# A change to a kernel

A Trainium2 kernel in raw Bass. Each change is traced through the code before it is run; then its result is given, and at the end why.

## The inputs

The reference program's inputs, by name, type and shape:

~~~text
L0_attn_X: float32 [8, 512, 256]
L0_attn_Wq: float32 [256, 1024]
L0_attn_Wk: float32 [256, 256]
L0_attn_Wv: float32 [256, 256]
L0_attn_Wpost: float32 [1024, 256]
L0_ffn_gate_w: float32 [64, 256]
L0_ffn_gate_bias: float32 [64]
L0_ffn_w_gate: float32 [64, 256, 128]
L0_ffn_w_up: float32 [64, 256, 128]
L0_ffn_w_down: float32 [64, 128, 256]
L1_attn_ln_g: float32 [256]
L1_attn_ln_b: float32 [256]
L1_attn_W_in: float32 [1024, 256]
L1_attn_W_x: float32 [96, 512]
L1_attn_W_dt: float32 [512, 64]
L1_attn_b_dt: float32 [512]
L1_attn_W_out: float32 [256, 512]
L1_attn_conv_w: float32 [512, 1, 4]
L1_attn_conv_b: float32 [512]
L1_attn_A_log: float32 [512, 16]
L1_attn_D_param: float32 [512]
L1_attn_alpha: float32 [1]
L1_ffn_W_in: float32 [2040, 256]
L1_ffn_b_in: float32 [2040]
L1_ffn_W_out: float32 [256, 2040]
~~~

## The kernel

This version passes the check below. Parts that the changes do not touch are left out, as marked.

~~~python
import concourse.bass as bass
from concourse import mybir
from contextlib import ExitStack
import numpy as np
NB, SEQ, DM = 8, 512, 256
P = 128
TILES = SEQ // P
NT = NB * TILES
KC = DM // P
HEADS, GROUPS, HD = 16, 4, 64
HPG = HEADS // GROUPS
EXPERTS, EG, TOPG, TOPK, CAP = 64, 8, 4, 8, 256
# ... lines 13 to 15 left out
DI, DS, DTR, DCONV = 512, 16, 64, 4
CB = DI // P
TREES, DEPTH = 8, 7
NODES = 2 ** (DEPTH + 1) - 1
INNER = 2 ** DEPTH - 1
HALF_STATES = DS // 2
# ... lines 22 to 30 stand in the diff
LAG_SCAN, LAG_C, LAG_ADD, LAG_S = 2, 3, 4, 5
ARENA = 20992
FIRST_AHEAD, ATTENTION_PER_ROUTING = 1, 0.6
SECOND_AHEAD, ATTENTION_PER_EXPERTS, WEIGHTS_PER_EXPERTS, ATTENTION_PER_COMBINE = 45, 0.25, 0.6, 0.6
# ... lines 35 to 37 left out
class Gate:
    def __init__(self, engine):
        self.engine, self.seen = engine, {}
    def wait_ge(self, sem, value):
        if value > self.seen.get(sem.name, 0):
            self.engine.wait_ge(sem, value)
            self.seen[sem.name] = value
class Parts:
# ... lines 46 to 50 left out
    def att_v(self, b, i): pass
    def att_lead(self, b, j): pass
    def att_step(self, b, n): pass
    def att_post(self, b, i): pass
    def att_s(self, b, i): pass
# ... lines 56 to 88 left out
ATT_STEPS = HEADS * TILES
SSM_STEPS = 2 * CB * HALF_STATES
def in_order(E):
    def attention(b):
        E.att_begin(b)
        yield 2.0
# ... lines 95 to 104 stand in the diff
            E.att_post(b, i)
            yield 3.5
            E.att_s(b, i)
    def routing(part):
        for j in range(8):
            E.route(part, j)
            yield 2.2
    def weights(part):
        E.weigh(part, -1)
        yield 2.2
        for k in range(TOPK):
            E.weigh(part, k)
# ... lines 117 to 183 left out
        for _ in g:
# ... lines 185 to 216 left out
    for _ in range(FIRST_AHEAD):
        next(first)
    for part in range(PARTS):
# ... lines 220 to 224 left out
    for _ in range(SECOND_AHEAD):
# ... lines 226 to 242 left out
def build_program(nc, X, Wq, Wk, Wv, Wpost, gateT, gate_bias, w_gate, w_up, w_down, ln_gb, WinT, WxT, WdtT,
# ... lines 244 to 246 left out
    ALU, ACT, AX = mybir.AluOpType, mybir.ActivationFunctionType, mybir.AxisListType
    ctx = ExitStack()
    def sem(name):
        return ctx.enter_context(nc.semaphore(name))
    def sems(name, n):
        return [sem(f"{name}{i}") for i in range(n)]
    def sb(name, shape, dt=fp32):
        return ctx.enter_context(nc.sbuf_tensor(name, shape, dt))
# ... lines 255 to 257 left out
    ident = sb("ident", [P, P])
    tri_sb, ones_sb = sb("tri_sb", [P, P], bf16), sb("ones_sb", [P, P], bf16)
    path_sb = sb("path_sb", [P, 2 * P], bf16)
    need_sb = sb("need_sb", [P, 2])
    ffn_b_sb = sb("ffn_b_sb", [P, 2 * TREES])
    ln_gb_sb = sb("ln_gb_sb", [P, 2, KC])
    chan_sb = sb("chan_sb", [P, CB, DCONV + 3])
    A_sb = sb("A_sb", [P, CB, DS])
    alpha_sb = sb("alpha_sb", [P, 1])
    mhalf = sb("mhalf", [P, 1])
    Wq_sb = sb("Wq_sb", [P, KC, HEADS * HD])
    Wk_sb = sb("Wk_sb", [P, KC, GROUPS * 2 * HD])
    Wv_sb = sb("Wv_sb", [P, KC, GROUPS * HD])
    Wpost_sb = sb("Wpost_sb", [P, HEADS // 2, DM])
    WinT_sb = sb("WinT_sb", [P, KC, 2 * DI])
    WxT_sb = sb("WxT_sb", [P, CB, DTR + 2 * DS])
    WdtT_sb = sb("WdtT_sb", [DTR, DI])
    WoutT_sb = sb("WoutT_sb", [P, CB, DM])
    stats0 = sb("stats0", [P, NT, 2])
    slot_idx = sb("slot_idx", [P, NT, TOPK], i32)
# ... lines 278 to 290 stand in the diff
    xn1 = sb("xn1", [P, TILES, DM])
    bst, bag = sb("bst", [P, TILES, 6]), sb("bag", [P, TILES, 2])
    rst = sb("rst", [P, TILES])
    g1 = sb("g1", [P, 2, TILES, DM])
    lnm = sb("lnm", [P, 2, 4, TILES])
    tree_in = [v.rearrange("p (b c) -> p b c", c=P) for v in (V_sb[:, 0, :], V_sb[:, 1, :], xaT[:, 0, 0:DM], xaT[:, 0, DM:SEQ])]
    tree_out = [V_sb[:, 2, :], V_sb[:, 3, :], xaT[:, 1, 0:DM], xaT[:, 1, DM:SEQ]]
    arena = sb("arena", [P, ARENA])
    at = [0]
    def part_of_arena(name, *dims, base=None):
        n = int(np.prod(dims))
        if base is not None:
            at[0] = base
        v = arena[:, at[0]:at[0] + n]
        if len(dims) == 2:
            v = v.rearrange("p (a b) -> p a b", b=dims[1])
        elif len(dims) == 3:
            v = v.rearrange("p (a b c) -> p a b c", b=dims[1], c=dims[2])
        at[0] += n
# ... lines 310 to 343 left out
    bank = [ctx.enter_context(nc.psum_tensor(f"bank{i}", [P, SEQ], fp32)) for i in range(8)]
    PROBT, AV, PROJ = 3, 4, 5
    MA, MB = 6, 7
# ... lines 347 to 349 left out
    def wide(src, dims):
        return bass.AP(src.tensor, src.offset, [list(src.ap[0])] + [list(d) for d in dims])
# ... lines 352 to 354 left out
    w_first, w_small, w_att, w_ssm, zeroed = sem("w_first"), sem("w_small"), sem("w_att"), sem("w_ssm"), sem("zeroed")
    pool_const, dve_zero, dve_tri, dve_path, a_exp, a_ok = (sem(n) for n in ("pool_const", "dve_zero", "dve_tri", "dve_path", "a_exp", "a_ok"))
# ... lines 357 to 359 left out
    dve_stats, pool_rsqrt = sem("dve_stats"), sem("pool_rsqrt")
    def stats_first(b):
        return b
    def stats_x1(b):
        return NB + 2 * b
    def stats_ssm(b):
# ... lines 366 to 375 stand in the diff
    xe_in, we_in, y_out = sems("xe_in", RING_E), sems("we_in", RING_E), sems("y_out", 2)
    exp_turn, exp_xT, exp_wide, exp_gated, exp_hidden, exp_narrow, exp_y = (sem("exp_" + n) for n in (
        "turn", "xT", "wide", "gated", "hidden", "narrow", "y"))
    x_cmb, gathered, stored = sems("x_cmb", 2), sems("gathered", RING_ROWS), sems("stored", 2)
    rows_zero, cmb_acc, cmb_silu, cmb_gate, cmb_x1, x1_norm = (sem(n) for n in ("rows_zero", "cmb_acc", "cmb_silu", "cmb_gate", "cmb_x1", "x1_norm"))
    tree_in_w, tree_out_w = sems("tree_in_w", 2), sems("tree_out_w", 2)
    (tree_tr, tree_xT, tree_logit, tree_act, tree_dec, tree_path, tree_mask, tree_proj, tree_oT, tree_turn, tree_g1) = (sem("tree_" + n) for n in (
        "tr", "xT", "logit", "act", "dec", "path", "mask", "proj", "oT", "turn", "g1"))
    bc_in = sems("bc_in", HALF_STATES)
    (bc_out, ssm_norm, ssm_tr, ssm_h, ssm_in, ssm_conv, ssm_xs, ssm_xdmm, ssm_xd, ssm_dtmm, ssm_abs, ssm_max, ssm_skip, ssm_soft, ssm_dt, ssm_u,
     ssm_decay, ssm_input, ssm_scan, ssm_c_pool, ssm_c_dve, ssm_pair, ssm_sum, ssm_y, ssm_resmm, ssm_res, ssm_gated, ssm_outmm, ssm_fin) = (
# ... lines 387 to 395 stand in the diff
        return b >= NB - 2
    def sums_before(b):
        return sum(SSM_STEPS if tensor_idle(i) else SSM_STEPS // 2 for i in range(b))
    def c_dve_before(b):
# ... lines 400 to 413 stand in the diff
        w = Gate(sp)
        def load_x(b):
            sp.dma_start(xn_all[:, b * TILES:(b + 1) * TILES, :], X[b].rearrange("(t p) d -> p t d", p=P)).then_inc(x_in[b], 16)
        class Sync(Parts):
# ... lines 418 to 431 left out
            def att_begin(self, b):
                if b >= 2:
                    w.wait_ge(cmb_x1, TILES * (b - 1))
                sp.dma_start(s_sb[:, b % 2], X[b].rearrange("(t p) d -> p t d", p=P)).then_inc(x_att[b % 2], 16)
            def fetch(self, n):
# ... lines 437 to 441 left out
                for j, src in enumerate((w_gate[n], w_up[n])):
                    sp.dma_start(we[:, r, j, :].rearrange("p (c i) -> p c i", c=KC), src.rearrange("(c p) i -> p c i", p=P)).then_inc(we_in[r], 16)
# ... lines 444 to 449 left out
                    self.fetch(n + RING_E - LAG_NARROW)
            def cmb_begin(self, b):
                w.wait_ge(stored[b % 2], 16 * (b // 2))
# ... lines 453 to 459 stand in the diff
                    w.wait_ge(tree_logit, 2 * (b * TREES + r - 1))
                else:
                    w.wait_ge(tree_proj, 2 * (b * TREES + r - 1))
                for half, m in enumerate((INNER, P)):
                    k, lo = 2 * (r % 2) + half, r * NODES + half * INNER
                    if kind == "in":
# ... lines 466 to 513 left out
    def _(act):
        w = Gate(act)
        class Scalar(Parts):
            def loads(self):
                for c in range(KC):
                    for half in range(2):
                        dst = Wk_sb[:, c, :].rearrange("p (g t d) -> p g t d", t=2, d=HD)[:, :, half, :]
                        act.dma_start(dst, Wk[c * P:(c + 1) * P, :].rearrange("p (g d) -> p g d", d=HD)).then_inc(w_att, 16)
                for dst, src in ((Wq_sb, Wq), (Wv_sb, Wv), (Wpost_sb, Wpost)):
                    act.dma_start(dst[:, :, :], src.rearrange("(c p) n -> p c n", p=P)).then_inc(w_att, 16)
            def first(self, b):
                for c in range(KC):
                    w.wait_ge(first_tr, 2 * b + c + 1)
                    w.wait_ge(first_logits, b - 1)
                    act.copy(xT_first[b % 2][:, c, :], bank[c + 2 * (b % 2)][:, :]).then_inc(first_xT, 1)
# ... lines 529 to 534 left out
            def a_const(self):
                w.wait_ge(w_small, W_SMALL)
                act.activation(A_sb[:, :, :], A_sb[:, :, :], ACT.Exp).then_inc(a_exp, 1)
            def att_begin(self, b):
# ... lines 539 to 545 stand in the diff
            def att_v(self, b, i):
# ... lines 547 to 598 stand in the diff
                    w.wait_ge(exp_wide, n + 1)
                    w.wait_ge(exp_hidden, n - 1)
                    act.activation(sg[:, n % 2, :], bank[MB][:, 0:CAP], ACT.Silu).then_inc(exp_gated, 1)
                n -= LAG_NARROW - LAG_WIDEN
                if 0 <= n < EXPERTS:
                    w.wait_ge(exp_narrow, n + 1)
                    w.wait_ge(y_out[n % 2], 16 * (n // 2))
                    act.copy(ye[:, n % 2, :, :].rearrange("p a b -> p (a b)"), bank[MA][:, :]).then_inc(exp_y, 1)
# ... lines 607 to 611 left out
            def tree_begin(self, b):
                for c in range(KC):
                    w.wait_ge(tree_tr, 2 * b + c + 1)
                    w.wait_ge(att_postmm, TILES * attended(b))
                    w.wait_ge(tree_turn, 2 * b)
                    act.copy(xT1[:, c, :], bank[2 + c][:, :]).then_inc(tree_xT, 1)
            def tree_a(self, b, r):
                if r == TREES:
                    return
                for half, m in enumerate((INNER, P)):
# ... lines 622 to 624 left out
                    act.activation(act_sb[0:m, k, :], bank[half][0:m, :], ACT.Silu,
                                   bias=ffn_b_sb[0:m, 2 * r + half:2 * r + half + 1]).then_inc(tree_act, 1)
            def tree_o(self, b):
                w.wait_ge(tree_proj, 2 * TREES * (b + 1))
                for c in range(KC):
                    act.copy(oT[:, c, :], bank[3 + c][:, :]).then_inc(tree_oT, 1)
            def tree_g(self, b):
                for j in range(2):
                    w.wait_ge(tree_turn, 2 * b + j + 1)
                    w.wait_ge(stored[b % 2], 16 * (b // 2))
                    act.activation(g1[:, b % 2, 2 * j:2 * j + 2, :].rearrange("p a b -> p (a b)"), bank[j][:, :], ACT.Silu).then_inc(tree_g1, 1)
            def ssm_h(self, b):
                for c in range(KC):
# ... lines 638 to 640 left out
                    act.activation(hT[:, c, :], bank[MA + c][:, :], ACT.Identity, scale=ln_gb_sb[:, 0, c:c + 1],
                                   bias=ln_gb_sb[:, 1, c:c + 1]).then_inc(ssm_h, 1)
# ... lines 643 to 647 left out
            def ssm_xd(self, b):
                w.wait_ge(ssm_xdmm, b + 1)
                act.copy(xd[0:DTR + 2 * DS, :], bank[MA][0:DTR + 2 * DS, :]).then_inc(ssm_xd, 1)
            def ssm_dt(self, b, cb):
                w.wait_ge(ssm_dtmm, CB * b + cb + 1)
                act.activation(soft[:, cb, :], bank[(MA, MB)[cb % 2]][:, :], ACT.Abs, bias=chan_sb[:, cb, DCONV + 1:DCONV + 2]).then_inc(ssm_abs, 1)
            def ssm_soft(self, b):
                w.wait_ge(ssm_abs, CB * (b + 1))
                act.activation(whole(soft), whole(soft), ACT.Exp, scale=-1.0).then_inc(ssm_soft, 1)
                w.wait_ge(ssm_soft, 2 * b + 1)
                act.activation(whole(soft), whole(soft), ACT.Ln, bias=1.0).then_inc(ssm_soft, 1)
            def ssm_step(self, b, k):
# ... lines 660 to 666 left out
                act.activation(dA[:, k % RING_DA, :], dt_sb[:, cb, :], ACT.Exp, scale=A_sb[:, cb, s:s + 1]).then_inc(ssm_decay, 1)
# ... lines 668 to 679 left out
    def _(dve):
# ... lines 681 to 705 left out
        class Vector(Parts):
# ... lines 707 to 719 left out
            def a_const(self):
                w.wait_ge(a_exp, 1)
                dve.tensor_scalar(A_sb[:, :, :], A_sb[:, :, :], -1.0, None, ALU.mult).then_inc(a_ok, 1)
            def att_begin(self, b):
# ... lines 724 to 759 stand in the diff
            def step(self, ins):
                ins.then_inc(routed, 1)
                steps[0] += 1
            def last_step(self):
                w.wait_ge(routed, steps[0])
            def route(self, part, j):
                t0, t1 = part * T, (part + 1) * T
                scores, sfc, R1, R2, R3 = (v[:, t0:t1, :] for v in RT)
                flat = "p a b -> p (a b)"
                narrow = [small[:, (part * 6 + i) * ROWS:(part * 6 + i + 1) * ROWS] for i in range(6)]
                m1, m2, n1, gsum, gpen = narrow[:5]
                K8 = narrow[5].rearrange("p (a b) -> p a b", b=TOPK)
                carry = [small[:, carry_at + (part + i) * EXPERTS:carry_at + (part + i + 1) * EXPERTS] for i in range(2)]
                G8 = "p a (g k) -> p (a g) k"
                sfc4, R14 = sfc.rearrange(G8, k=EPG), R1.rearrange(G8, k=EPG)
                gj = wide(gsum, [[EG, T], [0, EG], [1, EG]])
                gi = wide(gsum, [[EG, T], [1, EG], [0, EG]])
# ... lines 777 to 830 left out
                elif j == 5:
                    w.wait_ge(route_pos, 2 * part + 1)
                    dve.tensor_copy(R1, bank[6].rearrange("p (a b) -> p a b", b=EXPERTS)).then_inc(route_copied, 1)
                    w.wait_ge(route_pos, 2 * part + 2)
# ... lines 835 to 841 left out
                    w.wait_ge(route_copied, 2 * part + 2)
# ... lines 843 to 868 left out
            def weigh(self, part, k):
# ... lines 870 to 875 left out
                w.wait_ge(weighed, part)
                if k < 0:
                    self.step(dve.tensor_tensor(scores, scores, sel3, ALU.mult))
                    self.last_step()
                    w.wait_ge(route_idx, part + 1)
# ... lines 881 to 901 left out
            def exp_step(self, n):
# ... lines 903 to 907 left out
                if 0 <= n < EXPERTS:
                    w.wait_ge(exp_gated, n + 1)
                    w.wait_ge(exp_narrow, n - 1)
                    dve.tensor_tensor(he[:, n % 2, :], bank[MB][:, CAP:2 * CAP], sg[:, n % 2, :], ALU.mult).then_inc(exp_hidden, 1)
# ... lines 912 to 914 left out
            def cmb_step(self, b, n):
# ... lines 916 to 919 left out
                place = b * TILES * TOPK + m
                weight = slot_w[:, b * TILES + i, k:k + 1]
                w.wait_ge(gathered[r], 16 * (place // RING_ROWS + 1))
                if k == 0:
                    w.wait_ge(weighed, PARTS)
                    w.wait_ge(cmb_x1, b * TILES + i)
                    dve.tensor_scalar(acc_sb[:, :], rows_sb[:, r, :], weight, None, ALU.mult).then_inc(cmb_acc, 1)
                else:
                    w.wait_ge(cmb_acc, place)
                    dve.scalar_tensor_tensor(acc_sb[:, :], rows_sb[:, r, :], weight, acc_sb[:, :], ALU.mult, ALU.add).then_inc(cmb_acc, 1)
            def cmb_tile(self, b, i):
                w.wait_ge(cmb_silu, b * TILES + i + 1)
                w.wait_ge(att_s, TILES * (b + 1))
                dve.tensor_tensor(acc_sb[:, :], acc_sb[:, :], s_sb[:, b % 2, i, :], ALU.mult).then_inc(cmb_gate, 1)
# ... lines 934 to 945 left out
            def tree_a(self, b, r):
                if r >= 1:
                    self.mask(b, r - 1, 0)
                    self.mask(b, r - 1, 1)
# ... lines 950 to 956 stand in the diff
                k, m = 2 * (r % 2) + half, (INNER, P)[half]
                w.wait_ge(tree_path, 2 * (b * TREES + r) + half + 1)
# ... lines 959 to 965 stand in the diff
                w.wait_ge(x1_norm, b + 1)
                statistics(stats_ssm(b), xn1, lnm[:, b % 2, 2, :], lnm[:, b % 2, 3, :])
            def ssm_norm(self, b):
# ... lines 969 to 983 left out
            def ssm_in(self, b, cb):
                bk = (MA, MB)[cb % 2]
                at = DCONV * (CB * b + cb)
                w.wait_ge(ssm_in, CB * b + cb + 1)
                dve.tensor_scalar(y_sb[:, cb, :], bank[bk][:, :], chan_sb[:, cb, DCONV - 1:DCONV], chan_sb[:, cb, DCONV:DCONV + 1],
                                  ALU.mult, ALU.add).then_inc(ssm_conv, 1)
                for j in range(1, DCONV):
                    w.wait_ge(ssm_conv, at + j)
                    dve.scalar_tensor_tensor(y_sb[:, cb, j:], bank[bk][:, 0:SEQ - j], chan_sb[:, cb, DCONV - 1 - j:DCONV - j],
                                             y_sb[:, cb, j:], ALU.mult, ALU.add).then_inc(ssm_conv, 1)
            def ssm_dt(self, b, cb):
# ... lines 995 to 998 left out
                dve.tensor_scalar(y_sb[:, cb, :], xs[:, cb, :], chan_sb[:, cb, DCONV + 2:DCONV + 3], None, ALU.mult).then_inc(ssm_skip, 1)
            def ssm_u(self, b):
# ... lines 1001 to 1004 left out
                dve.tensor_tensor(whole(u_sb), whole(dt_sb), whole(xs), ALU.mult).then_inc(ssm_u, 1)
            def ssm_step(self, b, k):
                m = k - LAG_SCAN
                if 0 <= m < SSM_STEPS:
# ... lines 1009 to 1011 left out
                    dve.tensor_tensor_scan(v, dA[:, m % RING_DA, :], v, 0.0, ALU.mult, ALU.add).then_inc(ssm_scan, 1)
                m = k - LAG_C
                if 0 <= m < SSM_STEPS:
                    n = m % HALF_STATES
                    rnd = m // (CB * HALF_STATES)
                    if n % 2 or tensor_idle(b):
# ... lines 1018 to 1020 left out
                        dve.tensor_tensor(v, v, BC[:, n, 1, :], ALU.mult).then_inc(ssm_c_dve, 1)
# ... lines 1022 to 1035 left out
            def ssm_gate(self, b):
                w.wait_ge(ssm_res, CB * (b + 1))
                w.wait_ge(ssm_y, 2 * CB * (b + 1))
                dve.tensor_tensor(whole(y_sb), whole(y_sb), whole(res_sb), ALU.mult).then_inc(ssm_gated, 1)
            def ssm_out(self, b, i):
                fin, bk, sl = fin_sb[:, i, :], (MA, MB)[i % 2], b % 2
                at = 4 * (TILES * b + i)
                w.wait_ge(ssm_input, SSM_STEPS * (b + 1))
                w.wait_ge(ssm_c_pool, SSM_STEPS // 2 * min(b + 1, NB - 2))
                dve.tensor_scalar(fin, x1[:, sl, i, :], lnm[:, sl, 0, i:i + 1], lnm[:, sl, 1, i:i + 1], ALU.subtract, ALU.mult).then_inc(ssm_fin, 1)
                w.wait_ge(ssm_outmm, TILES * b + i + 1)
                w.wait_ge(ssm_fin, at + 1)
                w.wait_ge(w_small, W_SMALL)
                dve.scalar_tensor_tensor(fin, bank[bk][:, 0:DM], alpha_sb[:, 0:1], fin, ALU.mult, ALU.add).then_inc(ssm_fin, 1)
                w.wait_ge(ssm_fin, at + 2)
                w.wait_ge(tree_g1, 2 * (b + 1))
                dve.tensor_tensor(fin, fin, g1[:, sl, i, :], ALU.mult).then_inc(ssm_fin, 1)
                w.wait_ge(ssm_fin, at + 3)
# ... lines 1054 to 1056 left out
    def _(pool):
# ... lines 1058 to 1062 left out
        class Pool(Parts):
            def loads(self):
                pool.memset(ident[:, :], 0.0).then_inc(pool_const, 1)
# ... lines 1066 to 1072 left out
            def scatter(self, part):
                w.wait_ge(route_idx, part + 1)
# ... lines 1075 to 1080 left out
            def cmb_step(self, b, n):
# ... lines 1082 to 1084 left out
                place = b * TILES * TOPK + n
# ... lines 1086 to 1088 left out
                w.wait_ge(cmb_acc, place - RING_ROWS + 1)
# ... lines 1090 to 1095 left out
            def ssm_step(self, b, k):
                if k < SSM_STEPS:
# ... lines 1098 to 1109 left out
                    pool.tensor_tensor(st_sb[:, k % RING_S, :], u_sb[:, cb, :], BC[:, n, 0, :], ALU.mult).then_inc(ssm_input, 1)
                m = k - LAG_C
                if 0 <= m < SSM_STEPS and m % 2 == 0 and not tensor_idle(b):
# ... lines 1113 to 1115 left out
                    pool.tensor_tensor(v, v, BC[:, n, 1, :], ALU.mult).then_inc(ssm_c_pool, 1)
        in_order(Pool())
    @block.tensor
    def _(pe):
# ... lines 1120 to 1126 left out
        class Tensor(Parts):
            def first(self, b):
# ... lines 1129 to 1135 left out
                for i in range(TILES):
                    for c in range(KC):
                        ins = pe.matmul(bank[4 + e][:, i * EXPERTS:(i + 1) * EXPERTS], xT_first[e][:, c, i * P:(i + 1) * P], gw_sb[:, c, :],
                                        start=(c == 0), stop=(c == KC - 1))
                ins.then_inc(first_logits, 1)
            def att_begin(self, b):
                w.wait_ge(att_norm, b + 1)
                w.wait_ge(first_xT, 2 * NB)
                w.wait_ge(att_s, TILES * b)
                if b >= 2:
                    w.wait_ge(tree_mask, 2 * TREES * (b - 1))
                    w.wait_ge(tree_oT, 2 * (b - 1))
                turn(s_sb[:, b % 2], (2, 3), att_tr)
            def att_v(self, b, i):
                bk = 2 + i // 2
                w.wait_ge(att_xT, 2 * (b + 1))
                w.wait_ge(w_att, W_ATT)
                for c in range(KC):
                    ins = pe.matmul(bank[bk][:, (i % 2) * DM:(i % 2 + 1) * DM], xaT[:, c, i * P:(i + 1) * P], Wv_sb[:, c, :],
# ... lines 1155 to 1216 stand in the diff
                w.wait_ge(att_exp, ATT_STEPS * (b + 1))
                w.wait_ge(att_s, TILES * b + i - 1)
                for p in range(HEADS // 2):
                    ins = pe.matmul(bank[bk][:, 0:DM], AT[:, p, i * P:(i + 1) * P], Wpost_sb[:, p, :], start=(p == 0), stop=(p == HEADS // 2 - 1))
                ins.then_inc(att_postmm, 1)
            def route(self, part, j):
                if j != 5:
                    return
                sel_b = RT[4][:, part * ROUTE_TILES:(part + 1) * ROUTE_TILES, :].rearrange("p a b -> p (a b)")[:, 0:ROUTE_TILES * EXPERTS // 2].bitcast(bf16)
                w.wait_ge(route_sel, part + 1)
                w.wait_ge(dve_tri, 1)
                w.wait_ge(pool_const, 4)
                w.wait_ge(route_copied, 2 * part)
                for i, weight in enumerate((tri_sb, ones_sb)):
                    pe.matmul(bank[6 + i][:, :], weight[:, :], sel_b, start=True, stop=True).then_inc(route_pos, 1)
            def exp_step(self, n):
# ... lines 1233 to 1243 left out
                if 0 <= n < EXPERTS:
# ... lines 1245 to 1248 left out
                    for j in range(2):
                        weight = we[:, r, j, :].rearrange("p (c i) -> p c i", c=KC)
# ... lines 1251 to 1262 left out
            def tree_begin(self, b):
                w.wait_ge(x1_norm, b + 1)
                w.wait_ge(att_s, TILES * attended(b))
                w.wait_ge(tree_mask, 2 * TREES * b)
                w.wait_ge(tree_oT, 2 * b)
                turn(xn1, (2, 3), tree_tr)
            def logits(self, b, r, half):
# ... lines 1270 to 1272 left out
                w.wait_ge(att_exp, ATT_STEPS * attended(b))
# ... lines 1274 to 1294 left out
            def tree_b(self, b, r):
# ... lines 1296 to 1299 left out
                w.wait_ge(att_at, HEADS // 2 * attended(b))
# ... lines 1301 to 1307 left out
            def tree_g(self, b):
                w.wait_ge(tree_oT, 2 * (b + 1))
                w.wait_ge(tree_act, 2 * TREES * (b + 1))
                w.wait_ge(tree_dec, TREES * (b + 1))
                for i in range(TILES):
                    for c in range(KC):
                        ins = pe.transpose(bank[i // 2][:, (i % 2) * DM + c * P:(i % 2) * DM + (c + 1) * P], oT[:, c, i * P:(i + 1) * P], ident[:, :])
                    if i % 2:
                        ins.then_inc(tree_turn, 1)
# ... lines 1317 to 1324 left out
            def ssm_in(self, b, cb):
                bk = (MA, MB)[cb % 2]
# ... lines 1327 to 1344 left out
            def ssm_step(self, b, k):
# ... lines 1346 to 1358 left out
                pe.matmul(bank[MY][:, :], ident[:, :], v, start=first, stop=(n == HALF_STATES - 1)).then_inc(ssm_sum, 1)
# ... lines 1360 to 1367 left out
            def ssm_out(self, b, i):
                bk = (MA, MB)[i % 2]
# ... lines 1370 to 1378 left out
def host_layout(d):
# ... lines 1380 to 1397 left out
    before = np.tril(np.ones((EG, EG), f), -1)
# ... lines 1399 to 1419 left out
~~~

## The check

Each version is built for the chip and then run in the instruction-level simulator with its race detector on. The run must end, and the outputs must be finite and agree with the reference within bounds. A version can fail by a data race, a semaphore race, a deadlock, NaN or inf, wrong values, a read of memory that it has not written, or a refusal by the build. The simulator fills memory that was never written with NaN and refuses most reads of bytes that still belong to an earlier tile. The race detector takes semaphore waits and drains, with what follows from them, as order. Queue order serves between TensorE's matmuls and transposes, except in the row-tile case below; on another engine it does not order a compute instruction's write after an earlier compute instruction's read, whatever the distance. It also counts as data races, when nothing orders them, two engines on one PSUM bank and 32-partition quadrant, reads included; two matmuls from different row tiles of one tiling mode into one bank and quadrant; and two Pool instructions in which different Q7 cores both read or both write the same 16 partitions, the cores being counted from each operand's start partition. A wait on an engine's compute instruction covers its earlier compute instructions. Most reads of SBUF or PSUM bytes last written under another tensor's name are refused, padding included.

## Change 1, to the kernel above

~~~diff
--- before.py
+++ after.py
@@ -22,9 +22,9 @@
 EPS = 1e-5
 ROUTE_TILES = SEQ // EXPERTS
 PARTS = NT // ROUTE_TILES
-RING_Q, RING_P, RING_STAT = 3, 3, 4
-LAG_MAX, LAG_EXP, LAG_NORM, LAG_T, LAG_AV = 1, 2, 3, 4, 6
-NORM_TURN = 4
+RING_S_ATT, RING_P, RING_STAT = 3, 4, 4
+LAG_EXP, LAG_T, LAG_AV, LAG_RAN = 1, 2, 4, 5
+PAIRS, PAIR_STEPS = HEADS // 2, 2 * TILES
 RING_E, LAG_WIDEN, LAG_NARROW = 5, 1, 2
 RING_ROWS, LAG_ROWS = 4, 2
 RING_DA, RING_S = 3, 8
@@ -95,10 +95,10 @@
         for i in range(TILES):
             E.att_v(b, i)
             yield 2.0
-        for j in range(6):
+        for j in range(4):
             E.att_lead(b, j)
             yield 1.5
-        for n in range(ATT_STEPS + LAG_AV):
+        for n in range(ATT_STEPS + LAG_RAN):
             E.att_step(b, n)
             yield 2.0
         for i in range(TILES):
@@ -278,13 +278,15 @@
     slot_w = sb("slot_w", [P, NT, TOPK])
     s_sb = sb("s_sb", [P, 2, TILES, DM])
     xaT = sb("xaT", [P, KC, SEQ])
-    Kst = sb("Kst", [P, 2, 2, SEQ], f32r)
-    Qst = sb("Qst", [P, RING_Q, SEQ], f32r)
+    Kp = sb("Kp", [P, 2, SEQ])
+    Qp = sb("Qp", [P, 2, SEQ])
     V_sb = sb("V_sb", [P, TILES, GROUPS * HD])
     Pr = sb("Pr", [P, RING_P, SEQ])
     PT = sb("PT", [P, RING_P, TILES, P])
     AT = sb("AT", [P, HEADS // 2, SEQ])
-    negmax, rowsum, rowinv = (sb(n, [P, RING_STAT]) for n in ("negmax", "rowsum", "rowinv"))
+    negmax = sb("negmax", [P, RING_STAT])
+    rowsum, rowinv = (sb(n, [P, 2, PAIR_STEPS]) for n in ("rowsum", "rowinv"))
+    inv_bc = sb("inv_bc", [P, SEQ])
     rows_sb = sb("rows_sb", [P, RING_ROWS, DM])
     acc_sb = sb("acc_sb", [P, DM])
     x1 = sb("x1", [P, 2, TILES, DM])
@@ -366,10 +368,10 @@
         return NB + 2 * b + 1
     first_norm, first_tr, first_xT, first_logits, first_scores = (sem("first_" + n) for n in ("norm", "tr", "xT", "logits", "scores"))
     x_att = sems("x_att", 2)
-    (att_norm, att_tr, att_xT, att_vmm, att_v, att_proj, att_khi, att_klo, att_qhi, att_qlo, att_scored, att_max, att_exp, att_inv,
-     att_p_dve, att_p_act, att_turned, att_pt, att_av, att_at, att_postmm, att_s) = (sem("att_" + n) for n in (
-         "norm", "tr", "xT", "vmm", "v", "proj", "khi", "klo", "qhi", "qlo", "scored", "max", "exp", "inv",
-         "p_dve", "p_act", "turned", "pt", "av", "at", "postmm", "s"))
+    (att_norm, att_tr, att_xT, att_vmm, att_v, att_kmm, att_qmm, att_k, att_q, att_scored, att_max, att_exp, att_inv,
+     att_invmm, att_invbc, att_turned, att_pt, att_av, att_at, att_postmm, att_s) = (sem("att_" + n) for n in (
+         "norm", "tr", "xT", "vmm", "v", "kmm", "qmm", "k", "q", "scored", "max", "exp", "inv",
+         "invmm", "invbc", "turned", "pt", "av", "at", "postmm", "s"))
     routed, route_sel, route_pos, route_copied, route_idx, scattered, weighed = (sem(n) for n in (
         "routed", "route_sel", "route_pos", "route_copied", "route_idx", "scattered", "weighed"))
     N_SCATTER = NT * TOPK
@@ -387,9 +389,6 @@
          sem(n if n == "bc_out" else "ssm_" + n) for n in (
              "bc_out", "norm", "tr", "h", "in", "conv", "xs", "xdmm", "xd", "dtmm", "abs", "max", "skip", "soft", "dt", "u",
              "decay", "input", "scan", "c_pool", "c_dve", "pair", "sum", "y", "resmm", "res", "gated", "outmm", "fin"))
-    def proj_use(b, kind, which):
-        order = [("k", 0), ("q", 0), ("q", 1), ("k", 1), ("q", 2), ("q", 3), ("k", 2), ("q", 4), ("q", 5), ("k", 3), ("q", 6), ("q", 7)]
-        return order, b * len(order) + order.index((kind, which))
     def attended(b):
         return min(b + 2, NB)
     def tensor_idle(b):
@@ -400,14 +399,8 @@
         return sum(SSM_STEPS if tensor_idle(i) else SSM_STEPS // 2 for i in range(b))
     def ssm_place(k):
         return k // (CB * HALF_STATES), k // HALF_STATES % CB, k % HALF_STATES
-    plan = {}
-    for h in range(0, HEADS - 2, 2):
-        if (h + 2) % HPG == 0:
-            for j, what in enumerate(("product", "high", "low")):
-                plan[h * TILES + j] = (what, "k", (h + 2) // HPG)
-        for j, what in ((3, "product"), (4, "high"), (5, "low")):
-            plan[h * TILES + j] = (what, "q", h // 2 + 1)
-    lead = [("product", "k", 0), ("high", "k", 0), ("low", "k", 0), ("product", "q", 0), ("high", "q", 0), ("low", "q", 0)]
+    def att_place(n):
+        return n // PAIR_STEPS, n % PAIR_STEPS // 2, n % 2
     block = ctx.enter_context(nc.Block())
     @block.sync
     def _(sp):
@@ -453,7 +446,7 @@
                 w.wait_ge(weighed, PARTS)
                 sp.dma_start(x1[:, b % 2, :, :], X[b].rearrange("(t p) d -> p t d", p=P)).then_inc(x_cmb[b % 2], 16)
             def tree_w(self, b, kind, r):
-                w.wait_ge(att_av, ATT_STEPS * attended(b))
+                w.wait_ge(att_av, ATT_STEPS // 2 * attended(b))
                 w.wait_ge(att_vmm, 2 * attended(b))
                 w.wait_ge(tree_proj, 2 * TREES * b)
                 if kind == "in":
@@ -539,7 +532,7 @@
                 for c in range(KC):
                     w.wait_ge(att_tr, 2 * b + c + 1)
                     w.wait_ge(first_logits, NB)
-                    w.wait_ge(att_av, ATT_STEPS * b)
+                    w.wait_ge(att_av, ATT_STEPS // 2 * b)
                     if b >= 2:
                         w.wait_ge(tree_proj, 2 * TREES * (b - 1))
                     act.copy(xaT[:, c, :], bank[2 + c][:, :]).then_inc(att_xT, 1)
@@ -547,52 +540,45 @@
                 if i % 2:
                     w.wait_ge(att_vmm, 2 * b + i // 2 + 1)
                     act.copy(V_sb[:, i - 1:i + 1, :].rearrange("p a b -> p (a b)"), bank[2 + i // 2][:, :]).then_inc(att_v, 1)
-            def high(self, b, kind, which):
-                order, use = proj_use(b, kind, which)
-                w.wait_ge(att_proj, use + 1)
-                if kind == "k":
-                    w.wait_ge(att_scored, HPG * TILES * (GROUPS * b + which - 1))
-                    act.activation(Kst[:, which % 2, 0, :], bank[PROJ][:, :], ACT.Copy, scale=HD ** -0.5).then_inc(att_khi, 1)
-                    return
-                for j in range(2):
-                    h = 2 * which + j
-                    own = slice(j * HD, (j + 1) * HD)
-                    before = b * ATT_STEPS + TILES * (h - RING_Q + 1) if h >= RING_Q else b * ATT_STEPS
-                    w.wait_ge(att_scored, before)
-                    ins = act.copy(Qst[own, h % RING_Q, :], bank[PROJ][own, :])
-                    if j:
-                        ins.then_inc(att_qhi, 1)
+            def copy_k(self, b, g):
+                w.wait_ge(att_kmm, GROUPS * b + g + 1)
+                w.wait_ge(att_scored, ATT_STEPS // GROUPS * (GROUPS * b + g - 1))
+                act.activation(Kp[:, g % 2, :], bank[PROJ][:, :], ACT.Copy, scale=HD ** -0.5).then_inc(att_k, 1)
+            def copy_q(self, b, p):
+                w.wait_ge(att_qmm, PAIRS * b + p + 1)
+                w.wait_ge(att_scored, PAIR_STEPS * (PAIRS * b + p - 1))
+                act.copy(Qp[:, p % 2, :], bank[PROJ][:, :]).then_inc(att_q, 1)
             def att_lead(self, b, j):
-                if lead[j][0] == "high":
-                    self.high(b, *lead[j][1:])
+                if j == 1:
+                    self.copy_k(b, 0)
+                elif j == 3:
+                    self.copy_q(b, 0)
             def att_step(self, b, n):
-                if n in plan and plan[n][0] == "high":
-                    self.high(b, *plan[n][1:])
                 m = n - LAG_EXP
                 if 0 <= m < ATT_STEPS:
-                    w.wait_ge(att_max, b * ATT_STEPS + m + 1)
-                    w.wait_ge(att_turned, b * ATT_STEPS + m - RING_P + 1 if m >= RING_P else b * ATT_STEPS)
+                    p, i, j = att_place(m)
+                    place = b * ATT_STEPS + m
+                    w.wait_ge(att_max, place + 1)
+                    w.wait_ge(att_turned, place - RING_P + 1 if m >= RING_P else b * ATT_STEPS)
                     if m < RING_P and b >= 2:
                         w.wait_ge(tree_proj, 2 * TREES * (b - 1))
-                    act.activation(Pr[:, m % RING_P, :], bank[m % 3][:, :], ACT.Exp, bias=negmax[:, m % RING_STAT:m % RING_STAT + 1],
-                                   accum_out=rowsum[:, m % RING_STAT:m % RING_STAT + 1]).then_inc(att_exp, 1)
-                m = n - LAG_NORM
-                if 0 <= m < ATT_STEPS and m % NORM_TURN == 0:
-                    w.wait_ge(att_inv, b * ATT_STEPS + m + 1)
-                    act.activation(Pr[:, m % RING_P, :], Pr[:, m % RING_P, :], ACT.Identity,
-                                   scale=rowinv[:, m % RING_STAT:m % RING_STAT + 1]).then_inc(att_p_act, 1)
+                    act.activation(Pr[:, m % RING_P, :], bank[m % RING_S_ATT][:, :], ACT.Exp, bias=negmax[:, m % RING_STAT:m % RING_STAT + 1],
+                                   accum_out=rowsum[:, p % 2, 2 * i + j:2 * i + j + 1]).then_inc(att_exp, 1)
                 m = n - LAG_T
                 if 0 <= m < ATT_STEPS:
-                    w.wait_ge(att_turned, b * ATT_STEPS + m + 1)
-                    w.wait_ge(att_av, b * ATT_STEPS + m - RING_P + 1 if m >= RING_P else b * ATT_STEPS)
+                    place = b * ATT_STEPS + m
+                    w.wait_ge(att_turned, place + 1)
+                    w.wait_ge(att_av, (place - RING_P) // 2 + 1 if m >= RING_P else b * ATT_STEPS // 2)
                     act.copy(PT[:, m % RING_P, :, :].rearrange("p a b -> p (a b)"), bank[PROBT][:, :]).then_inc(att_pt, 1)
-                m = n - LAG_AV
-                if m >= 0 and m % (2 * TILES) == 2 * TILES - 1:
-                    w.wait_ge(att_av, b * ATT_STEPS + m + 1)
-                    w.wait_ge(att_postmm, TILES * b)
-                    if b >= 2:
-                        w.wait_ge(tree_turn, 2 * (b - 1))
-                    act.copy(AT[:, m // (2 * TILES), :], bank[AV][:, :]).then_inc(att_at, 1)
+                p, at = n // PAIR_STEPS, n % PAIR_STEPS
+                if at == 2 and p >= 1:
+                    w.wait_ge(att_invmm, PAIRS * b + p)
+                    w.wait_ge(att_at, PAIRS * b + p - 1)
+                    act.copy(inv_bc[:, :], bank[PROJ][:, :]).then_inc(att_invbc, 1)
+                if at == 5 and p + 1 < PAIRS:
+                    self.copy_q(b, p + 1)
+                if at == 7 and p + 1 < PAIRS and p % 2:
+                    self.copy_k(b, (p + 1) // 2)
             def exp_step(self, n):
                 n -= LAG_WIDEN
                 if 0 <= n < EXPERTS:
@@ -724,36 +710,25 @@
                 xa = s_sb[:, b % 2]
                 w.wait_ge(x_att[b % 2], 16 * (b // 2 + 1))
                 normalise(xa, xa, *first_stats(b)).then_inc(att_norm, 1)
-            def low(self, b, kind, which):
-                if kind == "k":
-                    w.wait_ge(att_khi, GROUPS * b + which + 1)
-                    dve.scalar_tensor_tensor(Kst[:, which % 2, 1, :], bank[PROJ][:, :], HD ** -0.5, Kst[:, which % 2, 0, :].bitcast(fp32),
-                                             ALU.mult, ALU.subtract).then_inc(att_klo, 1)
-                    return
-                w.wait_ge(att_qhi, HEADS // 2 * b + which + 1)
-                for j in range(2):
-                    own, other = slice(j * HD, (j + 1) * HD), slice((1 - j) * HD, (2 - j) * HD)
-                    slot = (2 * which + j) % RING_Q
-                    dve.tensor_tensor(Qst[other, slot, :], bank[PROJ][own, :], Qst[own, slot, :].bitcast(fp32), ALU.subtract).then_inc(att_qlo, 1)
-            def att_lead(self, b, j):
-                if lead[j][0] == "low":
-                    self.low(b, *lead[j][1:])
             def att_step(self, b, n):
-                if n in plan and plan[n][0] == "low":
-                    self.low(b, *plan[n][1:])
-                m = n - LAG_MAX
+                m = n - LAG_EXP
                 if 0 <= m < ATT_STEPS:
                     w.wait_ge(att_scored, b * ATT_STEPS + m + 1)
-                    w.wait_ge(att_p_act, (b * ATT_STEPS + m - 1) // NORM_TURN)
-                    dve.tensor_reduce(negmax[:, m % RING_STAT:m % RING_STAT + 1], bank[m % 3][:, :], AX.X, ALU.max, negate=True).then_inc(att_max, 1)
-                m = n - LAG_NORM
-                if 0 <= m < ATT_STEPS:
-                    q4, r = m % RING_STAT, m % RING_P
-                    w.wait_ge(att_exp, b * ATT_STEPS + m + 1)
-                    dve.reciprocal(rowinv[:, q4:q4 + 1], rowsum[:, q4:q4 + 1]).then_inc(att_inv, 1)
-                    if m % NORM_TURN:
-                        w.wait_ge(att_inv, b * ATT_STEPS + m + 1)
-                        dve.tensor_scalar(Pr[:, r, :], Pr[:, r, :], rowinv[:, q4:q4 + 1], None, ALU.mult).then_inc(att_p_dve, 1)
+                    dve.tensor_reduce(negmax[:, m % RING_STAT:m % RING_STAT + 1], bank[m % RING_S_ATT][:, :], AX.X, ALU.max, negate=True).then_inc(att_max, 1)
+                p, at = n // PAIR_STEPS - 1, n % PAIR_STEPS
+                if p < 0:
+                    return
+                use = PAIRS * b + p
+                if at == 1:
+                    w.wait_ge(att_exp, PAIR_STEPS * (use + 1))
+                    dve.reciprocal(rowinv[:, p % 2, :], rowsum[:, p % 2, :]).then_inc(att_inv, 1)
+                if at == LAG_AV:
+                    w.wait_ge(att_av, TILES * (use + 1))
+                    w.wait_ge(att_invbc, use + 1)
+                    w.wait_ge(att_postmm, TILES * b)
+                    if b >= 2:
+                        w.wait_ge(tree_turn, 2 * (b - 1))
+                    dve.tensor_tensor(AT[:, p, :], bank[AV][:, :], inv_bc[:, :], ALU.mult).then_inc(att_at, 1)
             def att_s(self, b, i):
                 w.wait_ge(att_postmm, TILES * b + i + 1)
                 dve.tensor_tensor(s_sb[:, b % 2, i, :], bank[2 + i % 2][:, 0:DM], s_sb[:, b % 2, i, :], ALU.add).then_inc(att_s, 1)
@@ -950,7 +925,7 @@
                 if r < TREES:
                     w.wait_ge(tree_act, 2 * (b * TREES + r) + 1)
                     w.wait_ge(tree_path, 2 * (b * TREES + r - 1) if r >= 2 else 2 * b * TREES)
-                    w.wait_ge(att_av, ATT_STEPS * attended(b))
+                    w.wait_ge(att_av, ATT_STEPS // 2 * attended(b))
                     dve.tensor_scalar(dec_sb[0:INNER, r % 2, :], bank[0][0:INNER, :], ffn_b_sb[0:INNER, 2 * r:2 * r + 1], 0.0,
                                       ALU.add, ALU.is_gt).then_inc(tree_dec, 1)
             def mask(self, b, r, half):
@@ -959,7 +934,7 @@
                 w.wait_ge(tree_act, 2 * (b * TREES + r) + half + 1)
                 w.wait_ge(tree_proj, 2 * (b * TREES + r - 2) + half + 1 if r >= 2 else 2 * b * TREES)
                 w.wait_ge(att_turned, ATT_STEPS * attended(b))
-                w.wait_ge(att_av, ATT_STEPS * attended(b))
+                w.wait_ge(att_av, ATT_STEPS // 2 * attended(b))
                 dve.scalar_tensor_tensor(masked[k][0:m, :], bank[2][0:m, :], need_sb[0:m, half:half + 1], act_sb[0:m, k, :],
                                          ALU.is_ge, ALU.mult).then_inc(tree_mask, 1)
             def ssm_stats(self, b):
@@ -1155,62 +1130,82 @@
                                     start=(c == 0), stop=(c == KC - 1))
                 if i % 2:
                     ins.then_inc(att_vmm, 1)
-            def product(self, b, kind, which):
-                order, use = proj_use(b, kind, which)
-                ks = [i for i in range(use % len(order)) if order[i][0] == "k"]
+            def product_k(self, b, g):
                 w.wait_ge(first_scores, NB)
-                w.wait_ge(att_klo, GROUPS * b + len(ks))
-                w.wait_ge(att_qlo, HEADS * b + 2 * (use % len(order) - len(ks)))
+                w.wait_ge(att_q, PAIRS * b + 2 * g)
+                w.wait_ge(att_invbc, PAIRS * b)
                 for c in range(KC):
-                    weight = (Wk_sb if kind == "k" else Wq_sb)[:, c, which * P:(which + 1) * P]
-                    ins = pe.matmul(bank[PROJ][:, :], weight, xaT[:, c, :], start=(c == 0), stop=(c == KC - 1))
-                ins.then_inc(att_proj, 1)
+                    ins = pe.matmul(bank[PROJ][:, :], Wk_sb[:, c, g * P:(g + 1) * P], xaT[:, c, :], start=(c == 0), stop=(c == KC - 1))
+                ins.then_inc(att_kmm, 1)
+            def product_q(self, b, p):
+                w.wait_ge(att_k, GROUPS * b + p // 2 + (p % 2 or p == 0))
+                w.wait_ge(att_invbc, PAIRS * b + p - 1)
+                for c in range(KC):
+                    ins = pe.matmul(bank[PROJ][:, :], Wq_sb[:, c, p * P:(p + 1) * P], xaT[:, c, :], start=(c == 0), stop=(c == KC - 1))
+                ins.then_inc(att_qmm, 1)
             def att_lead(self, b, j):
-                if lead[j][0] == "product":
-                    self.product(b, *lead[j][1:])
-            def att_step(self, b, n):
-                if n < ATT_STEPS:
-                    h, i = n // TILES, n % TILES
-                    g, bk = h // HPG, n % 3
-                    w.wait_ge(att_qlo, HEADS * b + h + 1)
-                    w.wait_ge(att_klo, GROUPS * b + g + 1)
-                    if n >= 3:
-                        w.wait_ge(att_exp, b * ATT_STEPS + n - 2)
+                if j == 0:
+                    self.product_k(b, 0)
+                elif j == 2:
+                    self.product_q(b, 0)
+            def score(self, b, n):
+                for m in (n, n + 1):
+                    p, i, j = att_place(m)
+                    if m >= RING_S_ATT:
+                        w.wait_ge(att_exp, b * ATT_STEPS + m - RING_S_ATT + 1)
                     else:
-                        w.wait_ge(att_v, 2 * b + 1)
+                        w.wait_ge(att_v, 2 * b + 1 if m < 2 else 2 * (b + 1))
                         w.wait_ge(att_exp, b * ATT_STEPS)
                         if b >= 2:
                             w.wait_ge(tree_g1, 2 * (b - 1))
-                    for part in range(2):
-                        ins = pe.matmul(bank[bk][:, :], Qst[:, h % RING_Q, i * P:(i + 1) * P], Kst[:, g % 2, part, :], start=(part == 0), stop=(part == 1))
-                    ins.then_inc(att_scored, 1)
-                    if n in plan and plan[n][0] == "product":
-                        self.product(b, *plan[n][1:])
-                m = n - LAG_T
+                    w.wait_ge(att_q, PAIRS * b + p + 1)
+                    w.wait_ge(att_k, GROUPS * b + p // 2 + 1)
+                    own = slice(j * HD, (j + 1) * HD)
+                    pe.matmul(bank[m % RING_S_ATT][:, :], Qp[own, p % 2, i * P:(i + 1) * P], Kp[own, p // 2 % 2, :], start=True, stop=True).then_inc(att_scored, 1)
+            def turn_p(self, b, m):
+                w.wait_ge(att_exp, b * ATT_STEPS + m + 1)
+                w.wait_ge(att_v, 2 * (b + 1))
+                w.wait_ge(att_pt, b * ATT_STEPS + m)
+                for c in range(TILES):
+                    ins = pe.transpose(bank[PROBT][:, c * P:(c + 1) * P], Pr[:, m % RING_P, c * P:(c + 1) * P], ident[:, :])
+                ins.then_inc(att_turned, 1)
+            def values(self, b, m, chunks):
+                p, i, _ = att_place(m)
+                w.wait_ge(att_pt, b * ATT_STEPS + m + 2)
+                w.wait_ge(att_at, PAIRS * b + p)
+                if b >= 2:
+                    w.wait_ge(tree_oT, 2 * (b - 1))
+                g = p // 2
+                for c in chunks:
+                    for j in range(2):
+                        ins = pe.matmul(bank[AV][j * HD:(j + 1) * HD, i * P:(i + 1) * P], V_sb[:, c, g * HD:(g + 1) * HD], PT[:, (m + j) % RING_P, c, :],
+                                        start=(c == 0), stop=(c == TILES - 1))
+                if c == TILES - 1:
+                    ins.then_inc(att_av, 1)
+            def spread(self, b, p):
+                w.wait_ge(att_inv, PAIRS * b + p + 1)
+                w.wait_ge(att_q, PAIRS * b + min(p + 2, PAIRS))
+                w.wait_ge(att_k, GROUPS * b + min(p + 1, PAIRS - 1) // 2 + 1)
+                for i in range(TILES):
+                    for j in range(2):
+                        own = rowinv[:, p % 2, 2 * i + j:2 * i + j + 1]
+                        ins = pe.matmul(bank[PROJ][j * HD:(j + 1) * HD, i * P:(i + 1) * P], wide(own, [[0, HD]]), ident[:, :], start=True, stop=True)
+                ins.then_inc(att_invmm, 1)
+            def att_step(self, b, n):
+                if n % 2 == 0 and n < ATT_STEPS:
+                    self.score(b, n)
+                if 0 <= n - LAG_T < ATT_STEPS:
+                    self.turn_p(b, n - LAG_T)
+                m = n - LAG_AV
                 if 0 <= m < ATT_STEPS:
-                    r = m % RING_P
-                    place = b * ATT_STEPS + m
-                    if m % NORM_TURN:
-                        w.wait_ge(att_p_dve, (NORM_TURN - 1) * (place // NORM_TURN) + m % NORM_TURN)
-                    else:
-                        w.wait_ge(att_p_act, place // NORM_TURN + 1)
-                    w.wait_ge(att_v, 2 * (b + 1))
-                    w.wait_ge(att_pt, place)
-                    for c in range(TILES):
-                        ins = pe.transpose(bank[PROBT][:, c * P:(c + 1) * P], Pr[:, r, c * P:(c + 1) * P], ident[:, :])
-                    ins.then_inc(att_turned, 1)
-                m = n - LAG_AV
-                if m >= 0:
-                    h, i = m // TILES, m % TILES
-                    r, g, j = m % RING_P, h // HPG, h % 2
-                    w.wait_ge(att_pt, b * ATT_STEPS + m + 1)
-                    w.wait_ge(att_at, HEADS // 2 * b + h // 2)
-                    if b >= 2:
-                        w.wait_ge(tree_oT, 2 * (b - 1))
-                    for c in range(TILES):
-                        ins = pe.matmul(bank[AV][j * HD:(j + 1) * HD, i * P:(i + 1) * P], V_sb[:, c, g * HD:(g + 1) * HD], PT[:, r, c, :],
-                                        start=(c == 0), stop=(c == TILES - 1))
-                    ins.then_inc(att_av, 1)
+                    self.values(b, m - m % 2, (0, 1) if m % 2 == 0 else (2, 3))
+                p, at = n // PAIR_STEPS, n % PAIR_STEPS
+                if at == 2 and p >= 1:
+                    self.spread(b, p - 1)
+                if at == 4 and p + 1 < PAIRS:
+                    self.product_q(b, p + 1)
+                if at == 6 and p + 1 < PAIRS and p % 2:
+                    self.product_k(b, (p + 1) // 2)
             def att_post(self, b, i):
                 bk = 2 + i % 2
                 w.wait_ge(att_at, HEADS // 2 * (b + 1))
~~~

### Trace

1. Hunks in order.
- Constants: rings become RING_S_ATT 3, RING_P 4, RING_STAT 4; lags become EXP 1, T 2, AV 4, RAN 5; PAIRS = 8, PAIR_STEPS = 8.
- `in_order`: four lead steps, and ATT_STEPS + 5 = 69 attention steps.
- Buffers: Kst and Qst give way to fp32 Kp and Qp; rowsum and rowinv become [P, 2, 8]; inv_bc is new.
- Semaphores: att_kmm, att_qmm, att_k, att_q, att_invmm and att_invbc are new; the hi/lo, proj and p_* ones go.
- `proj_use`, `plan` and `lead` are replaced by `att_place`.
- Sync, Scalar and Vector waits: att_av targets halve.
- Scalar: copy_k, copy_q, exp, PT copy, inv_bc copy. Vector: max, one reciprocal per pair, the AT multiply.
- Tensor: product_k, product_q, score in two row halves, turn_p, values in two halves, spread. Banks 0-2, PROBT 3, AV 4, PROJ 5.

2. Space. Kst (8 KiB) and Qst (6 KiB) go, 14 KiB per partition. Kp 4, Qp 4, inv_bc 2, one more Pr slot 2 and one more PT slot 2 make 14 KiB. The statistics grow by about 100 bytes. The full total cannot be formed from the printed lines, and the growth is negligible.

3. Score banks. Does a matmul from row tile 64 meet one from row tile 0 in one bank? n=0: m=0 (rows 0-63) takes bank 0, m=1 (rows 64-127) bank 1. n=2: m=2 takes bank 2, m=3 (rows 64-127) bank 0, last written by row tile 0. The line `w.wait_ge(att_exp, b * ATT_STEPS + m - RING_S_ATT + 1)` gives 1 for m=3: exp 0 is done, and it followed max 0 and score 0. m=62 takes bank 2 after exp 59. The row-tile order is carried by exp. For att_scored itself, the Trainium skill's TensorE page states that matmuls complete in program order, row packing included, so its counts stay in order.

4. Do the lags deadlock? At n=4 Tensor needs exp 2 (Scalar step 3), PT copies 0 and 1 (Scalar step 3; the turn of 1 was Tensor step 3), then runs values(0) on chunks 0 and 1. At n=5 it runs chunks 2 and 3, and att_av becomes 1. Scalar step 6 copies PT 4 into slot 0 after att_av >= (4-4)//2+1 = 1. That matches. The last values are at n=67 (m=63), giving 32 per batch, which is ATT_STEPS // 2, as the changed tree waits ask.

5. Pair boundary, p=0 ending. Vector step 9: reciprocal after att_exp 8 (Scalar step 8). Tensor step 10: spread(0) after att_inv 1, att_q 2, att_k 1. Scalar step 10 copies inv_bc. Vector step 12: the multiply waits att_av 4 (Tensor step 11) and att_invbc 1. Tensor step 12: values(8) waits att_at 1. No cycle. The last pair: spread(7) at n=66, the multiply at n=68, inside range(69).

6. spread's operand: `wide(own, [[0, HD]])` repeats one column 64 times as the stationary operand, so the product with ident puts rowinv[q] in column q on 64 partitions. The first-to-last shape is [64, 128] at PSUM partition 0 or 64. Column halves lie in different quadrants, so their `start` flags do not clear each other. In AV the two halves j likewise have separate quadrants, and each tile i finishes c=3 before the next i starts, though values is split over two steps.

7. Statistics buffers. negmax slot m%4 is rewritten after score m, which waited for exp m-3; that covers the read by exp m-4. rowsum half p%2 is rewritten by exp 8p after `att_max`, issued on Vector after the reciprocal of p-2; the wait covers it. rowinv is rewritten after Vector waited `att_invbc` for p-2, which follows that spread. These close.

8. Within attention, PROJ, bank 5, has three kinds of producer, all Tensor, and three Scalar readers. Order inside an odd pair p: spread at 2, product_q(p+1) at 4, product_k((p+1)//2) at 6. Scalar: inv_bc copy at 2, copy_q(p+1) at 5, copy_k at 7. Does each producer wait for the previous reader?
- spread(p-1): `att_q` >= 8b + min(p+1, 8), so copy_q(p) is done, and `att_k` covers any copy_k. Closed.
- product_q(p+1): `att_invbc` >= 8b + p, so the inv_bc copy for p-1 is done. Closed.
- product_k(g), `w.wait_ge(att_q, PAIRS * b + 2 * g)`: for p=1, g=1 the value is 8b + 2. copy_q(0) and copy_q(1) already make 2. The reader directly before is copy_q(2), the third increment. The wait does not cover it.

9. Does anything else order copy_q(2) before product_k(1)? b=0: product_q(2) is Tensor step 12; copy_q(2) is Scalar step 13, after exp 12 and the PT copy of 11 in that same step. Tensor before product_k at step 14:
- score(14): att_exp up to 15-3+1 = 13, that is exp 12, earlier than copy_q(2) on Scalar; att_q for p=1 is 2.
- turn_p(12): att_exp 13, att_pt 12, the latter PT copy 11, again issued before copy_q(2).
- values(10): att_pt 12, att_at 1, both earlier.
- product_k itself: att_invbc 8b, first_scores NB.

All stop one instruction short. The first later wait that needs att_q 3 is score(16), at step 16. So a Tensor write to bank 5, all quadrants, and the Scalar read `act.copy(Qp[:, p % 2, :], bank[PROJ][:, :])` are unordered. The Trainium skill's PSUM page describes such a write against a read of one bank and quadrant as a collision.

10. Could work interleaved between steps 12 and 14 hide it? Expert or tree steps may bring waits on later Scalar instructions; the exact interleaving is left out. During routing, Tensor acts only at j=5 and waits on route_sel, dve_tri, pool_const and route_copied, none from Scalar's copy. The pattern recurs at p=1, 3, 5 in each of eight batches, and being covered by chance every time is unlikely.

11. Could the race surface as something else first? Were the write early, Qp would hold K values and results would be wrong, but the detector reports the missing order already. product_q's own count `p // 2 + (p % 2 or p == 0)` gives 1 at p=2, confirming that q(2) precedes k(1), so a reader does stand between them.

12. Weighing: no deadlock, legality or initialisation fault was found. The one fault is the product_k wait short by one for g = 1, 2, 3, leaving bank PROJ overwritten without order against copy_q. The forecast is a data race.

Verdict before the run: it fails with a data race (chance of passing: 4 in 100).

### Result

The version failed with a data race.

~~~text
PsumBankConflict: PSUM bank conflict (core 0): PE WRITE(bank5) and the earlier Activation READ(bank5) both use PSUM bank 5, partitions 0-31, and nothing orders them: the earlier instruction is Activation instruction #69 and engine PE is only synchronized with Activation instructions through #68.
Prior Instruction I-1336 : ACT TensorCopy wait:S[att_scored]>=8 out=[dt.float32@Qp_set:[[1024, 128], [1, 512]]] in=[dt.float32@bank5_set:[[512, 128], [1, 512]]]  update:S[att_q]++1
Current Instruction I-18201 :  PE Matmult out=[dt.float32@bank5_set:[[512, 128], [1, 512]]] in=[dt.float32@xaT_set:[[1024, 128], [1, 512]], dt.float32@Wk_sb_set+128:[[1024, 128], [1, 128]]] start_tensor_calc=True stop_tensor_calc=False tile_size=(128, 128) tile_position=(0, 0) 
~~~

## Trying a fix

Steps 8 and 9 found this fault. The wait `att_scored` >= 8 fits `copy_q` only at b = 0, p = 2, Activation #69; the PE write is `product_k(1)`, synchronized through #68. It needs `att_q` 3; g = 2, 3 need 5, 7, while g = 0 keeps 8b.

~~~diff
--- before.py
+++ after.py
@@ -1133,5 +1133,5 @@
             def product_k(self, b, g):
                 w.wait_ge(first_scores, NB)
-                w.wait_ge(att_q, PAIRS * b + 2 * g)
+                w.wait_ge(att_q, PAIRS * b + 2 * g + (g > 0))
                 w.wait_ge(att_invbc, PAIRS * b)
                 for c in range(KC):
~~~

For g = 1, 2, 3 the count now includes `copy_q(2g)`, the last reader of `bank[PROJ]` before `product_k(g)`. That copy stands at step 5 of the pair and the product at step 6, and its own waits need only earlier Tensor work, so no deadlock follows. At g = 0 the 8b copies of earlier batches suffice. The other PROJ waits and ring counts recount as closed; a fault in left-out lines is the remaining risk. Chance of passing: 88 in 100.

The patched version passed the check.

The run confirms that the corrected count closes the reported race and that no second fault shows in the check; the patched version was not run on a chip. The patch cures the fault without extra order: `(g > 0)` adds only the bank's last reader, `copy_q(2g)`. Nothing of the change is given up. One line serves g = 1, 2 and 3, and the run tested them together. The printed code shows no other place to mend.

## Why change 1 failed

The deciding rule is the check's: two engines on one PSUM bank and quadrant need order, reads included.

Before the change, `product` waited on `att_klo` and `att_qlo`, whose counts covered every earlier projection use of bank PROJ.

The PSUM page says the chip does not arbitrate such an overlap, raises PSUM_COLLISION and mostly returns wrong data to the reader, so a run on the chip could end with that error and wrong values; no chip run is shown.

The trace in hindsight. Steps 8 and 9 decided it, naming the reader and the writer and a wait short by one.

Step 9 has one false sentence, "All stop one instruction short": only `att_pt` at least 12 does. `att_exp` at least 13 reaches exp 12, with the PT copy of 11 between it and `copy_q(2)`, so it stops two short; `att_at` and `att_invbc` reach nothing nearer. The conclusion stands.

Step 10 leaned on the left-out interleaving and on likelihood; the failing run settles that nothing interleaved covers the pair at b=0, g=1. The recurrences for g=2 and g=3 were not separately reported, and the patched version mends them with the same line.

To carry over. When one PSUM bank is shared by several producers with separate completion counters, list its producers and readers in issue order and check that each new write is ordered after the other engines' earlier reads. The write's own wait may give that order, or an earlier wait on its engine, but the count must include the last reader's own increment, that of a later compute instruction or drain of its engine, that of an instruction its engine issues after such a drain, or that of an instruction issued after a wait for one of these. Here `product_q(1)` has no wait of its own on `copy_q(0)`, and the `att_q` wait in `score(0)` orders it.
